# A change to a kernel

A Trainium2 kernel in Tile. Each change is traced through the code before it is run; then its result is given, and at the end why.

## The inputs

From the reference program:

~~~python
kernel_name = 'mk_perceiver_d2_seqx_r4_4dc64f'
~~~

The reference program's inputs, by name, type and shape:

~~~text
x: float32 [16, 64, 256]
ctx_1024: float32 [16, 1601, 256]
L0_xattn_Wq: float32 [256, 256]
L0_xattn_bq: float32 [256]
L0_xattn_Wk: float32 [256, 256]
L0_xattn_bk: float32 [256]
L0_xattn_Wv: float32 [256, 256]
L0_xattn_bv: float32 [256]
L0_attn_in_proj_w: float32 [1024, 256]
L0_attn_in_proj_b: float32 [1024]
L0_attn_conv_w: float32 [512, 1, 4]
L0_attn_conv_b: float32 [512]
L0_attn_x_proj_w: float32 [48, 512]
L0_attn_dt_proj_w: float32 [512, 16]
L0_attn_dt_proj_b: float32 [512]
L0_attn_A_log: float32 [512, 16]
L0_attn_D_param: float32 [512]
L0_attn_out_proj_w: float32 [256, 512]
L0_attn_out_proj_b: float32 [256]
L0_ffn_W_fc: float32 [1024, 256]
L0_ffn_W_proj: float32 [256, 1024]
L1_xattn_Wq: float32 [256, 256]
L1_xattn_bq: float32 [256]
L1_xattn_Wk: float32 [256, 256]
L1_xattn_bk: float32 [256]
L1_xattn_Wv: float32 [256, 256]
L1_xattn_bv: float32 [256]
L1_xattn_Wo: float32 [256, 256]
L1_xattn_bo: float32 [256]
L1_attn_Wq: float32 [256, 256]
L1_attn_bq: float32 [256]
L1_attn_Wk: float32 [256, 256]
L1_attn_bk: float32 [256]
L1_attn_Wv: float32 [256, 256]
L1_attn_bv: float32 [256]
L1_attn_Wo: float32 [256, 256]
L1_attn_bo: float32 [256]
L1_attn_Wtq: float32 [2, 256]
L1_attn_btq: float32 [2]
L1_attn_Wfq: float32 [256, 2]
L1_attn_bfq: float32 [256]
L1_ffn_gate_w: float32 [256, 8]
L1_ffn_gate_b: float32 [8]
L1_ffn_w1: float32 [8, 256, 256]
L1_ffn_b1: float32 [8, 256]
L1_ffn_w2: float32 [8, 256, 256]
L1_ffn_b2: float32 [8, 256]
~~~

## The kernel

This version passes the check below.

~~~python
import math
from contextlib import ExitStack
import numpy as np
import concourse.bass as bass
import concourse.tile as tile
from concourse import mybir
from concourse.masks import make_identity
from concourse._compat import with_exitstack
F32 = mybir.dt.float32
BF16 = mybir.dt.bfloat16
U8 = mybir.dt.uint8
AF = mybir.ActivationFunctionType
ALU = mybir.AluOpType
AX = mybir.AxisListType
PSUM = bass.MemoryType.PSUM
DRAM = bass.MemoryType.DRAM
P = 128
B, L, D = 16, 64, 256
NT = B * L
NTI = NT // P
KC = D // P
LK = 1601
NKB = LK // P
KTAIL = LK - NKB * P
DIN = 512
NE = DIN // P
DST = 16
DTR = 16
DBL = DTR + 2 * DST
DCONV = 4
XP = L + DCONV - 1
DFF = 1024
NF = DFF // P
H, DH = 16, 16
HPC = P // DH
NX = 8
EPS = 1e-5
NEG = -3.0e38
SN = 4
NG = DST // SN
SD = P // SN
SMALL = 0.01
GROUPS = [(0, 1), (1, 2), (3, 2), (5, 2), (7, 1)]
GT = 2 * P
STATES = 3
NSTREAM = 4
@with_exitstack
def kernel_body(ctx: ExitStack, tc: tile.TileContext, a: dict, out: bass.AP):
    nc = tc.nc
    A, V, G = nc.scalar, nc.vector, nc.gpsimd
    cpool = ctx.enter_context(tc.tile_pool(name="const", bufs=1))
    stats = ctx.enter_context(tc.tile_pool(name="stat", bufs=3))
    class Small:
        def __init__(self, key):
            self.key = key
        def tile(self, shape, dtype, tag, name):
            return stats.tile(shape, dtype, tag=f"{tag}_{self.key}", name=name)
    psS = ctx.enter_context(tc.tile_pool(name="psum", bufs=1, space=PSUM))
    dram = ctx.enter_context(tc.tile_pool(name="scratch", bufs=1, space=DRAM))
    def load(pool, name, shape, src, eng=None):
        t = pool.tile(shape, F32, name=name)
        (eng or nc.sync).dma_start(out=t, in_=src)
        return t
    def load_w(pool, name):
        rows, cols = a[name].shape
        return load(
            pool, name, [P, rows // P, cols], a[name].rearrange("(c p) n -> p c n", p=P)
        )
    def load_row(pool, name):
        n = a[name].shape[0]
        return load(pool, name, [P, n], a[name].partition_broadcast(P))
    def sized(pool, tag, k, T, bufs=1):
        t = pool.tile([P, k * GT], F32, tag=tag, name=tag, bufs=bufs)
        return t[:, 0 : k * T].rearrange("p (k t) -> p k t", k=k)
    def rows(t, n):
        return t.unsqueeze(1).to_broadcast([P, n, t.shape[-1]])
    xs = []
    for g, (i0, nt) in enumerate(GROUPS):
        xg = cpool.tile([P, nt, D], F32, name=f"x{g}")
        xs.append(xg)
    def token_tile(i):
        for g, (i0, nt) in enumerate(GROUPS):
            if i0 <= i < i0 + nt:
                return xs[g][:, i - i0 : i - i0 + 1, :]
    def load_x(g):
        i0, nt = GROUPS[g]
        nc.sync.dma_start(
            out=xs[g], in_=a["x"].rearrange("(i p) d -> p i d", p=P)[:, i0 : i0 + nt, :]
        )
    ident = cpool.tile([P, P], F32, name="ident")
    make_identity(nc, ident)
    identb = cpool.tile([P, P], BF16, name="identb")
    G.tensor_copy(identb, ident)
    eye64 = cpool.tile([P, L], F32, name="eye64")
    V.tensor_add(eye64, ident[:, 0:L], ident[:, L:P])
    fold = cpool.tile([P, SD], F32, name="fold")
    V.tensor_add(fold, eye64[:, 0:SD], eye64[:, SD:L])
    ones = cpool.tile([P, P], F32, name="ones")
    G.memset(ones, 1.0)
    halves = cpool.tile([P, P], F32, name="halves")
    G.memset(halves, 0.0)
    G.memset(halves[0:L, 0:L], 1.0)
    G.memset(halves[L:P, L:P], 1.0)
    causal = cpool.tile([P, L], F32, name="causal")
    G.memset(causal, 1.0)
    for r in range(2):
        G.affine_select(
            out=causal[r * L : (r + 1) * L, :],
            in_=causal[r * L : (r + 1) * L, :],
            compare_op=ALU.is_ge,
            fill=0.0,
            base=0,
            pattern=[[-1, L]],
            channel_multiplier=1,
        )
    cneg = cpool.tile([P, L], BF16, name="cneg")
    V.tensor_scalar(cneg, causal, -1.0, -NEG, ALU.add, ALU.mult)
    cneg3 = cpool.tile([P, L], F32, name="cneg3")
    V.tensor_scalar(cneg3, causal, -1.0, -NEG / 3, ALU.add, ALU.mult)
    hmask = cpool.tile([P, HPC], F32, name="hmask")
    G.memset(hmask, 1.0)
    for r in range(2):
        hm = hmask[r * L : (r + 1) * L, :]
        G.affine_select(
            out=hm, in_=hm, compare_op=ALU.is_ge, fill=0.0, base=0,
            pattern=[[-DH // 2, HPC]], channel_multiplier=1,
        )
        G.affine_select(
            out=hm, in_=hm, compare_op=ALU.is_ge, fill=0.0, base=DH // 2 - 1,
            pattern=[[DH // 2, HPC]], channel_multiplier=-1,
        )
    edesc = cpool.tile([P, NX], F32, name="edesc")
    for e in range(NX):
        G.memset(edesc[:, e : e + 1], float(NX - e))
    def const(name, v):
        t = cpool.tile([P, 1], F32, name=name)
        G.memset(t, v)
        return t
    A.preload_act_table_set("natural_log_exp_and_others")
    c_one = const("c_one", 1.0)
    c_mhalf = const("c_mhalf", -0.5)
    c_half = const("c_half", 0.5)
    def layernorm(new, bank, stp, x, nt):
        h = new("h", [P, nt, D])
        hT = new("hT", [P, KC, nt * P])
        mv = stp.tile([P, nt, 2], F32, tag="mv", name="mv")
        for j in range(nt):
            st = stp.tile([P, 6], F32, tag="bst", name="bst")
            V.bn_stats(st, x[:, j, :])
            V.bn_aggr(mv[:, j, :], st)
        rstd = stp.tile([P, nt], F32, tag="rstd", name="rstd")
        G.tensor_scalar(rstd, mv[:, :, 1], EPS, None, ALU.add)
        G.tensor_tensor(rstd, rstd, c_mhalf.to_broadcast([P, nt]), ALU.pow)
        nm = stp.tile([P, nt], F32, tag="nm", name="nm")
        G.tensor_scalar(nm, mv[:, :, 0], -1.0, None, ALU.mult)
        G.tensor_mul(nm, nm, rstd)
        for j in range(nt):
            A.activation(
                h[:, j, :], x[:, j, :], AF.Identity,
                bias=nm[:, j : j + 1], scale=rstd[:, j : j + 1],
            )
        transpose_tok(bank, h, hT, nt)
        return h, hT
    def transpose_tok(bank, src, dst, nt):
        pt = bank("pt_ps", [P, KC, nt * P])
        for c in range(KC):
            for j in range(nt):
                nc.tensor.transpose(
                    pt[:, c, j * P : (j + 1) * P], src[:, j, c * P : (c + 1) * P], ident
                )
        A.copy(dst, pt)
    def mm_T(ps, w, src, oc):
        nk = w.shape[1]
        for kc in range(nk):
            nc.tensor.matmul(
                ps, w[:, kc, oc * P : (oc + 1) * P], src[:, kc, :],
                start=(kc == 0), stop=(kc == nk - 1),
            )
    def mm_tok(ps, srcT, w, j):
        nk = w.shape[1]
        for kc in range(nk):
            nc.tensor.matmul(
                ps, srcT[:, kc, j * P : (j + 1) * P], w[:, kc, :],
                start=(kc == 0), stop=(kc == nk - 1),
            )
    SPLIT = 4
    chunks = [(o, min(512, LK - o)) for o in range(0, LK, 512)]
    blocks = [(j, P if j < NKB else KTAIL) for j in range(NKB + 1)]
    def fold_qk(pool, bank, wq, wk, bq, bk):
        w = {}
        ps = bank("fold_ps", [P, KC, D])
        for c in range(KC):
            mm_tok(ps[:, c, :], wq, wk, c)
        w["wqk"] = pool.tile([P, KC, D], F32, name="wqk")
        A.copy(w["wqk"], ps)
        prod = pool.tile([P, KC], F32, name="bqbk")
        V.tensor_mul(prod, bq, bk)
        ps = bank("foldb_ps", [P, 2 * KC + 1])
        for c in range(KC):
            mm_tok(ps[:, c : c + 1], wk, bq.unsqueeze(2), c)
            mm_tok(ps[:, KC + c : KC + c + 1], wq, bk.unsqueeze(2), c)
        for c in range(KC):
            nc.tensor.matmul(
                ps[:, 2 * KC : 2 * KC + 1], ones, prod[:, c : c + 1],
                start=(c == 0), stop=(c == KC - 1),
            )
        b = pool.tile([P, 2 * KC + 1], F32, name="bqk")
        A.copy(b, ps)
        w["bqk"], w["u"], w["bb"] = b[:, 0:KC], b[:, KC : 2 * KC], b[:, 2 * KC :]
        return w
    def folded_query(w, bank, hT, t, qb):
        ps = bank("qk_ps", [P, D + 1])
        for oc in range(KC):
            mm_T(ps[:, oc * P : (oc + 1) * P], w["wqk"], hT, oc)
        mm_tok(ps[:, D : D + 1], hT, w["u"].unsqueeze(2), 0)
        for oc in range(KC):
            A.activation(
                t[:, oc, :], ps[:, oc * P : (oc + 1) * P], AF.Identity,
                bias=w["bqk"][:, oc : oc + 1],
            )
        A.activation(qb, ps[:, D : D + 1], AF.Identity, bias=w["bb"])
    def l0_loads(pool, psp):
        n = "L0_xattn_"
        wqk = pool.tile([P, 2, KC, D], F32, tag="cT", name="wqk", bufs=7)
        for k, name in enumerate(("WqT", "WkT")):
            nc.sync.dma_start(
                out=wqk[:, k], in_=a[n + name].rearrange("(c p) n -> p c n", p=P)
            )
        bq, bk = (load(pool, n + k, [P, KC], a[n + k]) for k in ("bq", "bk"))
        return fold_qk(
            pool, lambda name, shape: psp.tile(shape, F32, tag="mm", name=name, bufs=2),
            wqk[:, 0], wqk[:, 1], bq, bk,
        )
    def load_ctxT(cp, i):
        t = {}
        for q, (o, n) in enumerate(chunks):
            for r in range(2):
                c = cp.tile([P, KC, n], F32, tag="cT" if n == 512 else "cTt", name="cT",
                            bufs=7 if n == 512 else 2)
                nc.sync.dma_start(out=c, in_=a["ctxT"][2 * i + r, :, :, o : o + n])
                t[r, q] = c
        return t
    def load_ctx(cp, i):
        t = {}
        for j0 in range(0, NKB, SPLIT):
            for r in range(2):
                b = 2 * i + r
                c = cp.tile([P, SPLIT, D], F32, tag="cn", name="cn", bufs=6)
                src = a["ctx"][b, 0 : NKB * P, :].rearrange("(p j) d -> p j d", j=NKB)
                nc.sync.dma_start(out=c, in_=src[:, j0 : j0 + SPLIT, :])
                for j in range(SPLIT):
                    t[r, j0 + j] = c[:, j, :]
        for r in range(2):
            c = cp.tile([KTAIL, D], F32, tag="cnt", name="cnt", bufs=2)
            nc.sync.dma_start(out=c, in_=a["ctx"][2 * i + r, NKB * P :, :])
            t[r, NKB] = c
        return t
    def l0_cross(w, cp, pp, psp, x, i):
        scale = 1.0 / math.sqrt(D)
        q = {}
        stp = Small("c")
        def bank(name, shape):
            return psp.tile(shape, F32, tag="mm", name=name, bufs=2)
        def new(name, shape):
            return pp.tile(shape, F32, tag=name, name=name)
        def query():
            q["cT"] = load_ctxT(cp, i)
            h, hT = layernorm(new, bank, stp, x, 1)
            q["qkT"] = new("qkT", [P, KC, P])
            q["qb"] = stp.tile([P, 1], F32, tag="qb", name="qb")
            folded_query(w, bank, hT, q["qkT"], q["qb"])
        def scores():
            q["cn"] = load_ctx(cp, i)
            pr = q["pr"] = new("pr", [P, LK])
            mx = None
            for k, (o, n) in enumerate(chunks):
                s_ps = psp.tile([P, 512], F32, tag="s", name="s_ps", bufs=2)
                for kc in range(KC):
                    for r in range(2):
                        nc.tensor.matmul(
                            s_ps[r * L : (r + 1) * L, :n],
                            q["qkT"][:, kc, r * L : (r + 1) * L],
                            q["cT"][r, k][:, kc, :],
                            start=(kc == 0), stop=(kc == KC - 1),
                        )
                m = stp.tile([P, 1], F32, tag="xmx", name="xmx")
                V.tensor_tensor_reduce(
                    out=pr[:, o : o + n], in0=s_ps[:, :n],
                    in1=w["zero"].to_broadcast([P, n]), scale=1.0,
                    scalar=NEG if mx is None else mx, op0=ALU.add, op1=ALU.max, accum_out=m,
                )
                mx = m
            nb = stp.tile([P, 1], F32, tag="xnb", name="xnb")
            G.tensor_add(nb, mx, q["qb"])
            G.tensor_sub(nb, q["qb"], nb)
            G.tensor_scalar(nb, nb, scale, None, ALU.mult)
            ssum = stp.tile([P, 1], F32, tag="xsum", name="xsum")
            A.activation(pr, pr, AF.Exp, bias=nb, scale=scale, accum_out=ssum)
            q["rs"] = stp.tile([P, 1], F32, tag="xrs", name="xrs")
            V.reciprocal(q["rs"], ssum)
        def values():
            pr = q["pr"]
            o_ps = psp.tile([P, D], F32, tag="o", name="o_ps", bufs=1)
            for g in range(0, NKB + 1, 4):
                grp = blocks[g : g + 4]
                pt = psp.tile([P, 4, P], F32, tag="tp", name="prT_ps", bufs=1)
                for j, n in grp:
                    nc.tensor.transpose(pt[:n, j % 4, :], pr[:, j * P : j * P + n], ident)
                n = grp[0][1]
                prT = pp.tile([P, 4, P], F32, tag="prT", name="prT", bufs=2)
                A.copy(prT[:n, 0 : len(grp), :], pt[:n, 0 : len(grp), :])
                for j, n in grp:
                    for r in range(2):
                        nc.tensor.matmul(
                            o_ps[r * L : (r + 1) * L, :],
                            prT[:n, j % 4, r * L : (r + 1) * L],
                            q["cn"][r, j],
                            start=(j == 0), stop=(j == NKB),
                        )
            o = pp.tile([P, 1, D], F32, tag="o", name="o", bufs=1)
            A.activation(o[:, 0, :], o_ps, AF.Copy, scale=q["rs"])
            oT = pp.tile([P, KC, P], F32, tag="oT", name="oT", bufs=1)
            transpose_tok(bank, o, oT, 1)
            ps = bank("wv_ps", [P, D])
            mm_tok(ps, oT, w["wv"], 0)
            V.tensor_add(x[:, 0, :], x[:, 0, :], ps)
        return query, scores, values
    def l0_ssm_loads(pool, late):
        w = {}
        n = "L0_attn_"
        w["in_w"] = load_w(pool, n + "in_proj_wT")
        w["in_b"] = load(pool, "in_b", [P, 2 * NE], a[n + "in_proj_b"])
        w["conv_w"] = load(pool, "conv_w", [P, NE, DCONV], a[n + "conv_w"])
        w["conv_b"] = load(pool, "conv_b", [P, NE], a[n + "conv_b"])
        w["xp_w"] = load_w(pool, n + "x_proj_wT")
        w["dt_w"] = load(pool, "dt_w", [DTR, DIN], a[n + "dt_proj_wT"])
        w["dt_b"] = load(pool, "dt_b", [P, NE], a[n + "dt_proj_b"])
        w["am"] = load(late, "A_log", [P, DIN // SD, NG], a[n + "A_log"])
        w["D"] = load(late, "D", [P, NE], a[n + "D_param"])
        w["out_w"] = load_w(late, n + "out_proj_wT")
        w["out_b"] = load_row(late, n + "out_proj_b")
        return w
    def l0_ssm_setup(w, pool, late):
        A.activation(w["am"], w["am"], AF.Exp)
        V.tensor_scalar(w["am"], w["am"], -1.0, None, ALU.mult)
        w["b3"] = pool.tile([P, NE], F32, name="b3")
        V.tensor_mul(w["b3"], w["conv_w"][:, :, DCONV - 1], w["in_b"][:, 0:NE])
        V.tensor_add(w["b3"], w["b3"], w["conv_b"])
        w["xpad"] = []
        for k in range(2):
            t = pool.tile([P, GT // L, XP], F32, name=f"xpad{k}")
            G.memset(t, 0.0)
            w["xpad"].append(t)
        w["decay"] = []
        for k in range(2):
            t = late.tile([P, 4 * GT], F32, name=f"decay{k}")
            G.memset(t, 0.0)
            w["decay"].append(t)
    def l0_ssm_prelude(w, pp, late, banks, g):
        i0, nt = GROUPS[g]
        T, nb = nt * P, 2 * nt
        x = xs[g]
        turns = [0]
        def bank(name, shape):
            turns[0] += 1
            pool, tag = banks[turns[0] % len(banks)]
            return pool.tile(shape, F32, tag=tag, name=name)
        def new(name, shape):
            if len(shape) == 3 and shape[1] == KC:
                return sized(pp, name, KC, T)
            return sized(pp, name, 1, nt * D).rearrange("p o (n d) -> p (o n) d", d=D)
        h, hT = layernorm(new, bank, Small("p"), x, nt)
        G.tensor_add(x, x, rows(w["out_b"], nt))
        ug = sized(late, f"ug{nt}", 2 * NE, T, bufs=nt)
        for oc in range(0, 2 * NE, 2):
            ps = bank("in_ps", [P, 2, T])
            for k in range(2):
                c = oc + k
                mm_T(ps[:, k, :], w["in_w"], hT, c)
                if c >= NE:
                    A.activation(
                        ug[:, c, :], ps[:, k, :], AF.Identity, bias=w["in_b"][:, c : c + 1]
                    )
                    continue
                xp = w["xpad"][c % 2][:, 0:nb, :]
                pv = ps[:, k, :].rearrange("p (b l) -> p b l", l=L)
                A.activation(
                    xp[:, :, DCONV - 1 :], pv, AF.Identity, bias=w["in_b"][:, c : c + 1]
                )
                cv = ug[:, c, :].rearrange("p (b l) -> p b l", l=L)
                A.activation(
                    cv, pv, AF.Identity, bias=w["b3"][:, c : c + 1],
                    scale=w["conv_w"][:, c, DCONV - 1 : DCONV],
                )
                for t in range(DCONV - 1):
                    V.scalar_tensor_tensor(
                        cv, xp[:, :, t : t + L], w["conv_w"][:, c, t : t + 1], cv,
                        ALU.mult, ALU.add,
                    )
        silu = A.activation(ug, ug, AF.Silu)
        with tc.high_priority(), tc.issue_after(silu.ins):
            A.preload_act_table_set("natural_log_exp_and_others")
        s = {"ug": ug}
        dbl = pp.tile([DBL, GT], F32, tag="dbl", name="dbl")[:, 0:T]
        ps = bank("dbl_ps", [DBL, T])
        for kc in range(NE):
            nc.tensor.matmul(
                ps, w["xp_w"][:, kc, :], ug[:, kc, :], start=(kc == 0), stop=(kc == NE - 1)
            )
        A.copy(dbl, ps)
        s["bc"] = dram.tile([2 * DST, T], F32, name=f"d_bc{g}")
        nc.sync.dma_start(out=s["bc"], in_=dbl[DTR:DBL, :])
        s["delta"] = dram.tile([DIN, T], F32, name=f"d_delta{g}")
        s["du"] = dram.tile([DIN, T], F32, name=f"d_du{g}")
        for hf in range(2):
            shp = [P, 2, T]
            ps = bank("dt_ps", shp)
            e = sized(pp, "spe", 2, T)
            vp = sized(pp, "spv", 2, T)
            for k in range(2):
                c = 2 * hf + k
                nc.tensor.matmul(
                    ps[:, k, :], w["dt_w"][:, c * P : (c + 1) * P], dbl[0:DTR, :],
                    start=True, stop=True,
                )
                A.activation(e[:, k, :], ps[:, k, :], AF.Abs, bias=w["dt_b"][:, c : c + 1])
                A.activation(vp[:, k, :], ps[:, k, :], AF.Relu, bias=w["dt_b"][:, c : c + 1])
            A.activation(e, e, AF.Exp, scale=-1.0)
            lg = sized(pp, "spl", 2, T)
            A.activation(lg, e, AF.Ln, bias=c_one)
            du = sized(pp, "spd", 2, T)
            A.activation(du, e, AF.Identity, bias=c_mhalf, scale=1.0 / 3.0)
            mk = pp.tile([P, 2, GT], U8, tag="spm", name="spm")[:, :, 0:T]
            V.tensor_scalar(mk, e, SMALL, None, ALU.is_lt)
            G.tensor_mul(du, du, e)
            V.scalar_tensor_tensor(du, du, 1.0, e, ALU.add, ALU.mult)
            V.copy_predicated(lg, mk, du)
            G.tensor_add(vp, vp, lg)
            V.tensor_mul(du, vp, ug[:, 2 * hf : 2 * hf + 2, :])
            for k, t in (("delta", vp), ("du", du)):
                nc.sync.dma_start(
                    out=s[k].rearrange("(c p) t -> p c t", p=P)[:, 2 * hf : 2 * hf + 2, :],
                    in_=t,
                )
        return s
    turn = [0]
    scratch = []
    def l0_ssm_state(w, pp, s, g):
        i0, nt = GROUPS[g]
        T, nb = nt * P, 2 * nt
        x = xs[g]
        bc = []
        for q in range(2):
            t = sized(pp, f"bc{q}", NG, T)
            for n in range(SN):
                src = s["bc"][q * DST : (q + 1) * DST, :].rearrange(
                    "(m n) t -> n m t", n=SN
                )[n]
                nc.sync.dma_start(
                    out=t[n * SD : (n + 1) * SD, :, :], in_=src.partition_broadcast(SD)
                )
            bc.append(t)
        yg = sized(pp, "yg", NE, T)
        for c in range(NE):
            rep = {}
            for k in ("delta", "du"):
                t = sized(pp, "rep_" + k, 4, T, bufs=2)
                src = s[k][c * P : (c + 1) * P, :].rearrange("(k d) t -> d k t", d=SD)
                for n in range(SN):
                    nc.sync.dma_start(out=t[n * SD : (n + 1) * SD, :, :], in_=src)
                rep[k] = t
            y_ps = psS.tile([P, T], F32, tag="y", name="y_ps")
            for m in range(NG):
                da = w["decay"][turn[0] % 2][:, 0 : 4 * T]
                turn[0] += 1
                dav = da.rearrange("p (b l) -> p b l", l=L)
                for k in range(4):
                    A.activation(
                        dav[:, k * nb : (k + 1) * nb, 1:],
                        rep["delta"][:, k, :].rearrange("p (b l) -> p b l", l=L)[:, :, 1:],
                        AF.Exp,
                        scale=w["am"][:, c * 4 + k, m : m + 1],
                    )
                hs = sized(pp, "hs", 4, T, bufs=2)
                shp = [P, 4, T]
                V.tensor_mul(hs, rep["du"], bc[0][:, m, :].unsqueeze(1).to_broadcast(shp))
                hf = hs.rearrange("p k t -> p (k t)")
                V.tensor_tensor_scan(hf, da, hf, 0.0, ALU.mult, ALU.add)
                V.tensor_mul(hs, hs, bc[1][:, m, :].unsqueeze(1).to_broadcast(shp))
                with tc.high_priority(10**6):
                    for k in range(4):
                        nc.tensor.matmul(
                            y_ps[k * SD : (k + 1) * SD, :], fold, hs[:, k, :],
                            start=(m == 0), stop=(m == NG - 1),
                        )
            V.scalar_tensor_tensor(
                yg[:, c, :], s["ug"][:, c, :], w["D"][:, c : c + 1], y_ps, ALU.mult, ALU.add
            )
            G.tensor_mul(yg[:, c, :], yg[:, c, :], s["ug"][:, NE + c, :])
        ps = psS.tile([P, nt, D], F32, tag="y", name="so_ps")
        for j in range(nt):
            mm_tok(ps[:, j, :], yg, w["out_w"], j)
        V.tensor_add(x, x, ps)
    class Stream:
        def __init__(self, pool, psp, k):
            self.pool, self.k, self.turn = pool, k, 0
            self.banks = [(psp, f"bank{k}", 1 if k == NSTREAM - 1 else 2)]
            self.small = Small(k)
        def new(self, name, shape):
            big = math.prod(shape[1:]) > D
            return self.pool.tile(
                shape, F32, tag=f"{'b' if big else 'a'}{self.k}", name=name,
                bufs=3 if big else 7,
            )
        def bank(self, name, shape):
            self.turn += 1
            pool, tag, bufs = self.banks[self.turn % len(self.banks)]
            return pool.tile(shape, F32, tag=tag, name=name, bufs=bufs)
    def l0_ffn(w, st, i0):
        nt = 1
        T = nt * P
        x = token_tile(i0)
        h, hT = layernorm(st.new, st.bank, st.small, x, nt)
        f = st.pool.tile([P, NF, T], F32, tag="f", name="f")
        for oc in range(0, NF, 2):
            ps = st.bank("fc_ps", [P, 2, T])
            for k in range(2):
                mm_T(ps[:, k, :], w["fc"], hT, oc + k)
            A.activation(f[:, oc : oc + 2, :], ps, AF.Relu)
            A.activation(f[:, oc : oc + 2, :], f[:, oc : oc + 2, :], AF.Square)
        ps = st.bank("pj_ps", [P, nt, D])
        for j in range(nt):
            mm_tok(ps[:, j, :], f, w["proj"], j)
        shp = [P, nt, D]
        y = st.new("y", shp)
        A.copy(y, ps)
        total = st.new("total", shp)
        V.tensor_scalar(total, y, 1.0, None, ALU.is_gt)
        mem = y
        for s in range(1, 5):
            q = st.new("q", shp)
            V.scalar_tensor_tensor(q, mem, 1.0, y, ALU.is_gt, ALU.subtract)
            nm = st.new("mem", shp)
            V.scalar_tensor_tensor(nm, mem, 0.9, q, ALU.mult, ALU.subtract)
            mem = nm
            V.scalar_tensor_tensor(total, mem, 1.0, total, ALU.is_gt, ALU.add)
        V.scalar_tensor_tensor(x, total, 0.2, x, ALU.mult, ALU.add)
    def swapped(st, t, name):
        o = st.new(name, t.shape)
        for r in range(2):
            A.copy(o[r * L : (r + 1) * L], t[(1 - r) * L : (2 - r) * L])
        return o
    def l1_cross_keys(w, st, i0):
        nt = 1
        T, nb = nt * P, 2 * nt
        tshp = [P, KC, T]
        cT = st.new("c64", tshp)
        nc.sync.dma_start(out=cT, in_=a["c64T"][:, :, i0 * P : i0 * P + T])
        ps = st.bank("v_ps", [P, nt, D])
        for j in range(nt):
            mm_tok(ps[:, j, :], cT, w["wv"], j)
        v = st.new("v1", [P, nt, D])
        A.copy(v, ps)
        vb = w["vb"][st.k]
        for r in range(2):
            for hp in range(2):
                s = v[r * L : (r + 1) * L].rearrange("p i (j h d) -> p i j h d", h=2, d=DH)
                d = vb[hp * L : (hp + 1) * L, 0:nb].rearrange(
                    "p (i r) j h d -> p r i j h d", r=2
                )
                G.tensor_copy(d[:, r, :, :, hp, :], s[:, :, :, hp, :])
        kT = st.new("kT1", tshp)
        ps = st.bank("k_ps", tshp)
        for oc in range(KC):
            mm_T(ps[:, oc, :], w["wk"], cT, oc)
            A.activation(
                kT[:, oc, :], ps[:, oc, :], AF.Identity, bias=w["bk"][:, oc : oc + 1]
            )
        ku = st.new("ku", tshp)
        for t, tab in ((ku, "sin"), (kT, "cos")):
            G.tensor_mul(
                t.rearrange("p c (b l) -> p (c b) l", l=L),
                kT.rearrange("p c (b l) -> p (c b) l", l=L),
                w[tab][:, 0, :].unsqueeze(1).to_broadcast([P, KC * nb, L]),
            )
        G.tensor_add(kT, kT, swapped(st, ku, "ks"))
        return kT, vb
    def l1_cross(w, st, i0, keys):
        nt = 1
        T, nb = nt * P, 2 * nt
        kT, vb = keys
        x = token_tile(i0)
        stp = st.small
        h, hT = layernorm(st.new, st.bank, st.small, x, nt)
        G.tensor_add(x, x, rows(w["bo"], nt))
        qT = st.new("qT1", [P, KC, T])
        qu = st.new("qu", [P, KC, T])
        ps = st.bank("q_ps", [P, KC, T])
        for oc in range(KC):
            mm_T(ps[:, oc, :], w["wq"], hT, oc)
            for t, tab in ((qT, "cos"), (qu, "sin")):
                V.scalar_tensor_tensor(
                    t[:, oc, :].rearrange("p (b l) -> p b l", l=L),
                    ps[:, oc, :].rearrange("p (b l) -> p b l", l=L),
                    w["bq"][:, oc : oc + 1],
                    w[tab][:, 1, :].unsqueeze(1).to_broadcast([P, nb, L]),
                    ALU.add, ALU.mult,
                )
        V.tensor_add(qT, qT, swapped(st, qu, "qs"))
        pTs, su = {}, {}
        def scores(i, c):
            if c == 0:
                su[i] = stp.tile([P, H], F32, tag="wsu", name="wsu")
            s_ps = st.bank("s1_ps", [P, HPC, L])
            nc.tensor.matmul(
                s_ps, identb, cneg.unsqueeze(1).to_broadcast([P, HPC, L]),
                start=True, stop=False,
            )
            for r in range(2):
                tok = slice((2 * i + r) * L, (2 * i + r + 1) * L)
                ke = st.new("ke", [P, HPC, L])
                G.tensor_mul(
                    ke,
                    kT[:, c, tok].unsqueeze(1).to_broadcast([P, HPC, L]),
                    hmask.unsqueeze(2).to_broadcast([P, HPC, L]),
                )
                nc.tensor.matmul(
                    s_ps[r * L : (r + 1) * L], qT[:, c, tok], ke, start=False, stop=True
                )
            nmx = stp.tile([P, HPC], F32, tag="wmx", name="wmx")
            V.tensor_reduce(nmx, s_ps, AX.X, ALU.max, negate=True)
            sm = st.new("sm", [P, HPC, L])
            for k in range(HPC):
                A.activation(
                    sm[:, k, :], s_ps[:, k, :], AF.Exp, bias=nmx[:, k : k + 1],
                    accum_out=su[i][:, c * HPC + k : c * HPC + k + 1],
                )
            pTs[i, c] = sm
        def transposed(i, c):
            smf = pTs[i, c].rearrange("p h k -> p (h k)")
            pt = st.bank("p1_ps", [P, 4, P])
            for j in range(4):
                nc.tensor.transpose(pt[:, j, :], smf[:, j * P : (j + 1) * P], ident)
            pT = st.new("pT", [P, 4, P])
            A.copy(pT, pt)
            pTs[i, c] = pT
        def output(i):
            rs = stp.tile([P, H], F32, tag="wrs", name="wrs")
            V.reciprocal(rs, su[i])
            o_ps = st.bank("o1_ps", [P, H, DH])
            for j in range(H // 2):
                for r in range(2):
                    nc.tensor.matmul(
                        o_ps[r * L : (r + 1) * L, 2 * j : 2 * j + 2, :],
                        pTs[i, j // 4][:, j % 4, r * L : (r + 1) * L],
                        vb[:, 2 * i + r, j],
                        start=True, stop=True,
                    )
            o = st.new("o1", [P, 1, D])
            V.tensor_mul(
                o[:, 0, :].rearrange("p (h d) -> p h d", d=DH), o_ps,
                rs.unsqueeze(2).to_broadcast([P, H, DH]),
            )
            oT = st.new("oT1", [P, KC, P])
            transpose_tok(st.bank, o, oT, 1)
            ps = st.bank("f1_ps", [P, D])
            mm_tok(ps, oT, w["wo"], 0)
            V.tensor_add(x[:, i, :], x[:, i, :], ps)
        todo = [(i, c) for i in range(nt) for c in range(KC)]
        for n, (i, c) in enumerate(todo):
            scores(i, c)
            if n > 0:
                transposed(*todo[n - 1])
                if todo[n - 1][1] == KC - 1:
                    output(todo[n - 1][0])
        transposed(*todo[-1])
        output(nt - 1)
    def l1_self(w, st, i0):
        nt = 1
        T, nb = nt * P, 2 * nt
        x = token_tile(i0)
        stp = st.small
        bshp = [P, nt, L]
        tshp = [P, KC, T]
        h, hT = layernorm(st.new, st.bank, st.small, x, nt)
        G.tensor_add(x, x, h)
        ps = st.bank("qp_ps", [P, 2, nt, L])
        for m in range(2):
            for kc in range(KC):
                for r in range(2):
                    nc.tensor.matmul(
                        ps[r * L : (r + 1) * L, m],
                        w["wrep"][:, kc, m, :],
                        hT[:, kc, :].rearrange("p (i r k) -> p r i k", r=2, k=L)[:, r],
                        start=(kc == 0), stop=(kc == KC - 1),
                    )
        qpj = st.new("qpj", [P, 2, nt, L])
        for m in range(2):
            A.activation(qpj[:, m], ps[:, m], AF.Identity, bias=w["btq"][:, m : m + 1])
        qT = st.new("qT2", tshp)
        qb = stp.tile([P, 1], F32, tag="sqb", name="sqb")
        folded_query(w, st.bank, hT, qT, qb)
        shp = [P, 2 * nt, L]
        qpf = qpj.rearrange("p m i k -> p (m i) k")
        diff = st.new("diff", [P, 2, nt, L])
        difff = diff.rearrange("p m i k -> p (m i) k")
        V.tensor_mul(difff, qpf, eye64.unsqueeze(1).to_broadcast(shp))
        qpi = stp.tile([P, 2, nt], F32, tag="qpi", name="qpi")
        qif = qpi.rearrange("p m i -> p (m i)")
        V.tensor_reduce(qif, difff, AX.X, ALU.add)
        G.tensor_sub(difff, qpf, qif.unsqueeze(2).to_broadcast(shp))
        sq = st.new("sq", [P, 2, nt, L])
        A.activation(sq, diff, AF.Square)
        dist = st.new("dist", bshp)
        G.tensor_add(dist, sq[:, 0], sq[:, 1])
        def batch_sum(s, m, name):
            ps = st.bank(name, [P, nt])
            nc.tensor.matmul(ps, m, s, start=True, stop=True)
            return ps
        sums = stp.tile([P, 2, nt], F32, tag="sums", name="sums")
        V.tensor_reduce(sums[:, 0], dist, AX.X, ALU.add)
        nmean = stp.tile([P, nt], F32, tag="dmean", name="dmean")
        A.activation(
            nmean, batch_sum(sums[:, 0], halves, "bs1_ps"), AF.Copy, scale=-1.0 / (L * L)
        )
        for i in range(nt):
            A.activation(
                sq[:, 0, i], dist[:, i], AF.Square, bias=nmean[:, i : i + 1],
                accum_out=sums[:, 1, i : i + 1],
            )
        thr = stp.tile([P, nt], F32, tag="dthr", name="dthr")
        A.activation(
            thr, batch_sum(sums[:, 1], halves, "bs2_ps"), AF.Copy, scale=1.0 / (L * L - 1)
        )
        G.tensor_tensor(thr, thr, c_half.to_broadcast([P, nt]), ALU.pow)
        G.tensor_scalar(thr, thr, 1.25, None, ALU.mult)
        G.tensor_sub(thr, thr, nmean)
        bad = diff[:, 1]
        A.activation(bad, bad, AF.Abs, scale=4096.0)
        V.scalar_tensor_tensor(bad, bad, 1e-37, diff[:, 0], ALU.max, ALU.is_le)
        for i in range(nt):
            V.scalar_tensor_tensor(
                bad[:, i], dist[:, i], thr[:, i : i + 1], bad[:, i], ALU.is_gt, ALU.add
            )
        V.scalar_tensor_tensor(
            bad, bad, NEG / 3, cneg3.unsqueeze(1).to_broadcast(bshp), ALU.mult, ALU.add
        )
        r3 = stp.tile([P, nt, 3], F32, tag="r3", name="r3")
        G.memset(r3, 1.0)
        qsq = stp.tile([P, 2, nt], F32, tag="qsq", name="qsq")
        G.tensor_mul(qsq, qpi, qpi)
        rn = stp.tile([P, nt], F32, tag="rn", name="rn")
        G.tensor_add(rn, qsq[:, 0], qsq[:, 1])
        G.tensor_scalar(rn, rn, 1e-24, None, ALU.max)
        G.tensor_tensor(rn, rn, c_mhalf.to_broadcast([P, nt]), ALU.pow)
        for m in range(2):
            G.tensor_mul(r3[:, :, m], qpi[:, m], rn)
        r3T = st.new("r3T", [3, nt, P])
        pt = st.bank("r3_ps", [P, nt, P])
        for j in range(nt):
            nc.tensor.transpose(pt[:3, j, :], r3[:, j, :], ident)
        A.copy(r3T, pt[:3])
        s_ps = st.bank("s2_ps", bshp)
        for i in range(nt):
            for c in range(KC):
                for r in range(2):
                    tok = slice((2 * i + r) * L, (2 * i + r + 1) * L)
                    nc.tensor.matmul(
                        s_ps[r * L : (r + 1) * L, i, :], qT[:, c, tok], hT[:, c, tok],
                        start=(c == 0), stop=(c == KC - 1),
                    )
        sm = st.new("sm2", bshp)
        V.scalar_tensor_tensor(sm, s_ps, qb, bad, ALU.add, ALU.add)
        nmx = stp.tile([P, nt], F32, tag="smx", name="smx")
        V.tensor_reduce(nmx, sm, AX.X, ALU.max, negate=True)
        scale = 1.0 / math.sqrt(D)
        G.tensor_scalar(nmx, nmx, scale, None, ALU.mult)
        su = stp.tile([P, nt], F32, tag="ssu", name="ssu")
        for i in range(nt):
            A.activation(
                sm[:, i], sm[:, i], AF.Exp, bias=nmx[:, i : i + 1], scale=scale,
                accum_out=su[:, i : i + 1],
            )
        rs = stp.tile([P, nt], F32, tag="srs", name="srs")
        V.reciprocal(rs, su)
        pb = w["pb"][st.k]
        for r in range(2):
            hf = slice(r * L, (r + 1) * L)
            G.tensor_mul(
                pb[hf, 0:nt, hf], sm[hf], rs[hf].unsqueeze(2).to_broadcast([L, nt, L])
            )
        pbT = st.new("pbT", [P, nt, P])
        pt = st.bank("pb_ps", [P, nt, P])
        for j in range(nt):
            nc.tensor.transpose(pt[:, j, :], pb[:, j, :], ident)
        A.copy(pbT, pt)
        cxT = st.new("cxT", tshp)
        ps = st.bank("cx_ps", tshp)
        for c in range(KC):
            for i in range(nt):
                nc.tensor.matmul(
                    ps[:, c, i * P : (i + 1) * P], h[:, i, c * P : (c + 1) * P], pbT[:, i, :],
                    start=True, stop=True,
                )
        A.copy(cxT, ps)
        ps = st.bank("f2_ps", [P, nt, D])
        for j in range(nt):
            for c in range(KC):
                nc.tensor.matmul(
                    ps[:, j, :], cxT[:, c, j * P : (j + 1) * P], w["wvo"][:, c, :],
                    start=(c == 0), stop=False,
                )
            nc.tensor.matmul(ps[:, j, :], r3T[:, j, :], w["f3"], start=False, stop=True)
        V.tensor_add(x, x, ps)
    def l1_moe(w, st, i0):
        nt = 1
        T = nt * P
        stp = st.small
        x = token_tile(i0)
        h, hT = layernorm(st.new, st.bank, st.small, x, nt)
        shp = [P, nt, NX]
        g_ps = st.bank("g_ps", shp)
        for i in range(nt):
            for kc in range(KC):
                nc.tensor.matmul(
                    g_ps[:, i, :], hT[:, kc, i * P : (i + 1) * P], w["gate_w"][:, kc, :],
                    start=(kc == 0), stop=(kc == KC - 1),
                )
        s = stp.tile(shp, F32, tag="gs", name="gs")
        V.tensor_add(s, g_ps, rows(w["gate_b"], nt))
        ed = edesc.unsqueeze(1).to_broadcast(shp)
        def first_best(src, tag):
            m = stp.tile([P, nt], F32, tag="m" + tag, name="m" + tag)
            V.tensor_reduce(m, src, AX.X, ALU.max)
            oh = stp.tile(shp, F32, tag="oh" + tag, name="oh" + tag)
            V.tensor_tensor(oh, src, m.unsqueeze(2).to_broadcast(shp), ALU.is_equal)
            V.tensor_mul(oh, oh, ed)
            V.tensor_reduce(m, oh, AX.X, ALU.max)
            V.tensor_tensor(oh, ed, m.unsqueeze(2).to_broadcast(shp), ALU.is_equal)
            return oh
        oh1 = first_best(s, "1")
        s2 = stp.tile(shp, F32, tag="s2", name="s2")
        V.scalar_tensor_tensor(s2, oh1, NEG, s, ALU.mult, ALU.add)
        oh2 = first_best(s2, "2")
        comb = stp.tile(shp, F32, tag="comb", name="comb")
        V.tensor_add(comb, oh1, oh2)
        V.tensor_mul(comb, comb, s)
        cbT = st.new("cbT", [NX, nt, P])
        pt = st.bank("cb_ps", [P, nt, P])
        for j in range(nt):
            nc.tensor.transpose(pt[:NX, j, :], comb[:, j, :], ident)
        A.copy(cbT, pt[:NX])
        ps = st.bank("b2_ps", [P, nt, D])
        for j in range(nt):
            nc.tensor.matmul(ps[:, j, :], cbT[:, j, :], w["b2"], start=True, stop=True)
        V.tensor_add(x, x, ps)
        hes = {}
        def hidden(e):
            we = []
            for k in ("w1", "w2"):
                t = st.pool.tile([P, KC, D], F32, tag="expert", name=k, bufs=4)
                nc.sync.dma_start(
                    out=t, in_=a["L1_ffn_" + k][e].rearrange("(c p) n -> p c n", p=P)
                )
                we.append(t)
            he = st.new("he", [P, KC, T])
            ps = st.bank("he_ps", [P, KC, T])
            for oc in range(KC):
                mm_T(ps[:, oc, :], we[0], hT, oc)
                A.activation(
                    he[:, oc, :], ps[:, oc, :], AF.Relu,
                    bias=w["b1"][:, e * KC + oc : e * KC + oc + 1],
                )
            hes[e] = he, we[1]
        def expert_out(e):
            he, w2 = hes.pop(e)
            ps = st.bank("eo_ps", [P, nt, D])
            for j in range(nt):
                mm_tok(ps[:, j, :], he, w2, j)
                V.scalar_tensor_tensor(
                    x[:, j, :], ps[:, j, :], comb[:, j, e : e + 1], x[:, j, :],
                    ALU.mult, ALU.add,
                )
        hidden(0)
        for e in range(NX):
            if e + 1 < NX:
                hidden(e + 1)
            expert_out(e)
        nc.sync.dma_start(
            out=out.rearrange("(i p) d -> p i d", p=P)[:, i0 : i0 + nt, :], in_=x
        )
    sp = ctx.enter_context(tc.tile_pool(name="ssm", bufs=1))
    with tc.tile_pool(name="c0", bufs=1, side="right") as wp, tc.tile_pool(
        name="c0w", bufs=2, side="right"
    ) as pp, tc.tile_pool(name="prel", bufs=1, side="right") as pre, tc.tile_pool(
        name="c0ps", bufs=1, space=PSUM
    ) as psp:
        load_x(0)
        w0 = l0_loads(wp, psp)
        w0["zero"] = wp.tile([P, 1], F32, name="zero")
        G.memset(w0["zero"], 0.0)
        parts = []
        for g, (i0, nt) in enumerate(GROUPS):
            for j in range(nt):
                parts.append(l0_cross(w0, wp, pp, psp, xs[g][:, j : j + 1, :], i0 + j))
        parts[0][0]()
        parts[0][1]()
        w0["wv"] = load_w(wp, "L0_xattn_Wv")
        bv = load_row(wp, "L0_xattn_bv")
        for g in range(1, len(GROUPS)):
            load_x(g)
        parts[1][0]()
        ws = l0_ssm_loads(pre, sp)
        l0_ssm_setup(ws, pre, sp)
        banks = [(psp, "p"), (psS, "y")]
        for g, (i0, nt) in enumerate(GROUPS):
            for i in range(i0, i0 + nt):
                if i + 1 < NTI:
                    parts[i + 1][1]()
                parts[i][2]()
                if i + 2 < NTI:
                    parts[i + 2][0]()
            with tc.high_priority(3 * 10**5):
                G.tensor_add(xs[g], xs[g], rows(bv, nt))
            with tc.high_priority(2 * 10**5):
                s = l0_ssm_prelude(ws, pre, sp, banks[: 2 if g == 0 else 1], g)
            scratch.append(s)
            if g < STATES:
                with tc.high_priority(10**5):
                    l0_ssm_state(ws, sp, s, g)
    wp = ctx.enter_context(tc.tile_pool(name="late", bufs=1, side="right"))
    pp = ctx.enter_context(tc.tile_pool(name="latew", bufs=1, side="right"))
    psD = ctx.enter_context(tc.tile_pool(name="psD", bufs=1, space=PSUM))
    streams = [Stream(pp, psD, k) for k in range(NSTREAM)]
    wf = {"fc": load_w(wp, "L0_ffn_W_fcT"), "proj": load_w(wp, "L0_ffn_W_projT")}
    n = "L1_xattn_"
    wx = {k: load_w(wp, f"{n}W{k[1:]}T") for k in ("wq", "wk", "wv", "wo")}
    wx |= {k: load(wp, n + k, [P, KC], a[n + k]) for k in ("bq", "bk")}
    wx |= {k: load(wp, k, [P, 2, L], a["rope_" + k]) for k in ("cos", "sin")}
    wx["vb"] = [wp.tile([P, 2, H // 2, 2, DH], F32, name=f"vb{k}") for k in range(NSTREAM)]
    for t in wx["vb"]:
        G.memset(t, 0.0)
    wx["bo"] = load_row(wp, n + "bo")
    bvx = load(wp, n + "bv", [P, KC], a[n + "bv"])
    bvr = streams[0].new("bvr", [P, KC, P])
    G.tensor_copy(bvr, bvx.unsqueeze(2).to_broadcast([P, KC, P]))
    ps = streams[0].bank("bo_ps", [P, D])
    mm_tok(ps, bvr, wx["wo"], 0)
    V.tensor_add(wx["bo"], wx["bo"], ps)
    n = "L1_attn_"
    raw = {}
    for k in ("Wq", "Wk", "Wv", "WoT"):
        raw[k] = pp.tile([P, KC, D], F32, tag="expert", name=k, bufs=4)
        nc.sync.dma_start(out=raw[k], in_=a[n + k].rearrange("(c p) n -> p c n", p=P))
    bq, bk, bv = (load(wp, n + k, [P, KC], a[n + k]) for k in ("bq", "bk", "bv"))
    wa = fold_qk(wp, streams[2].bank, raw["Wq"], raw["Wk"], bq, bk)
    wa["wvo"] = wp.tile([P, KC, D], F32, name="wvo")
    ps = streams[2].bank("wvo_ps", [P, KC, D])
    for c in range(KC):
        mm_tok(ps[:, c, :], raw["Wv"], raw["WoT"], c)
    A.copy(wa["wvo"], ps)
    wtq = load_w(wp, n + "WtqT")
    wa["wrep"] = wp.tile([P, KC, 2, L], F32, name="wrep")
    G.tensor_copy(wa["wrep"], wtq.unsqueeze(3).to_broadcast([P, KC, 2, L]))
    wa["btq"] = load_row(wp, n + "btq")
    fq = streams[0].new("fq", [3, D])
    nc.sync.dma_start(out=fq[0:2, :], in_=a[n + "WfqT"])
    nc.sync.dma_start(out=fq[2:3, :], in_=a[n + "bfq"])
    bo3 = streams[0].new("bo3", [3, D])
    G.memset(bo3, 0.0)
    nc.sync.dma_start(out=bo3[2:3, :], in_=a[n + "bo"])
    bv3 = wp.tile([P, KC, 3], F32, name="bv3")
    G.memset(bv3, 0.0)
    G.tensor_copy(bv3[:, :, 2], bv)
    ps = streams[1].bank("f3_ps", [3, D])
    for c in range(KC):
        nc.tensor.matmul(
            ps, bv3[:, c, :], raw["WoT"][:, c, :], start=(c == 0), stop=(c == KC - 1)
        )
    V.tensor_add(bo3, bo3, ps)
    wa["f3"] = wp.tile([3, D], F32, name="f3")
    V.scalar_tensor_tensor(wa["f3"], fq, 0.1, bo3, ALU.mult, ALU.add)
    wa["pb"] = [wp.tile([P, 1, P], F32, name=f"pb{k}") for k in range(NSTREAM)]
    for t in wa["pb"]:
        G.memset(t, 0.0)
    n = "L1_ffn_"
    wm = {
        "gate_w": load_w(wp, n + "gate_w"),
        "gate_b": load_row(wp, n + "gate_b"),
        "b1": load(wp, "b1", [P, NX * KC], a[n + "b1"]),
        "b2": load(wp, "b2", [NX, D], a[n + "b2"]),
    }
    for g, (i0, nt) in enumerate(GROUPS):
        if g >= STATES:
            with tc.high_priority(10**5):
                l0_ssm_state(ws, sp, scratch[g], g)
    for i in range(NTI):
        st = streams[i % NSTREAM]
        if i == NTI - 1:
            st.banks.append((psS, "y", 1))
        keys = l1_cross_keys(wx, st, i)
        l0_ffn(wf, st, i)
        l1_cross(wx, st, i, keys)
        l1_self(wa, st, i)
        l1_moe(wm, st, i)
def _columns(v):
    v = v.reshape((v.shape[0] // P, P) + v.shape[1:])
    return v.swapaxes(0, 1)
def _arrange(i):
    ctx = i["ctx_1024"]
    n = {"x": i["x"].reshape(NT, D), "ctx": ctx}
    main = ctx[:, : NKB * P].reshape(B, P, NKB, KC, P).transpose(0, 4, 3, 2, 1)
    tail = ctx[:, NKB * P :].reshape(B, KTAIL, KC, P).transpose(0, 3, 2, 1)
    n["ctxT"] = np.concatenate([main.reshape(B, P, KC, NKB * P), tail], axis=3)
    n["c64T"] = ctx[:, :L].reshape(NT, KC, P).transpose(2, 1, 0)
    n["L0_xattn_Wv"] = i["L0_xattn_Wv"]
    for k in ("Wq", "Wk"):
        n[f"L0_xattn_{k}T"] = i["L0_xattn_" + k].T
    n["L0_xattn_bv"] = i["L0_xattn_bv"]
    for k in ("L0_xattn_bq", "L0_xattn_bk", "L0_attn_in_proj_b", "L0_attn_conv_b",
              "L0_attn_dt_proj_b", "L0_attn_D_param", "L1_attn_bq", "L1_attn_bk", "L1_attn_bv",
              "L1_xattn_bv"):
        n[k] = _columns(i[k])
    n["L0_attn_A_log"] = (
        i["L0_attn_A_log"].reshape(DIN // SD, SD, NG, SN).transpose(3, 1, 0, 2)
        .reshape(P, DIN // SD, NG)
    )
    n["L0_attn_conv_w"] = _columns(i["L0_attn_conv_w"].reshape(DIN, DCONV))
    for k in ("L0_attn_in_proj_w", "L0_attn_x_proj_w", "L0_attn_dt_proj_w", "L0_attn_out_proj_w",
              "L0_ffn_W_fc", "L0_ffn_W_proj", "L1_xattn_Wv", "L1_xattn_Wo", "L1_attn_Wo",
              "L1_attn_Wtq", "L1_attn_Wfq"):
        n[k + "T"] = i[k].T
    order = np.arange(D).reshape(KC, HPC, 2, DH // 2).swapaxes(1, 2).reshape(D)
    for k in "qk":
        n[f"L1_xattn_W{k}T"] = i[f"L1_xattn_W{k}"][order].T
        n[f"L1_xattn_b{k}"] = _columns(i[f"L1_xattn_b{k}"][order])
    for k in ("L0_attn_out_proj_b", "L1_xattn_bo", "L1_attn_btq", "L1_attn_Wq", "L1_attn_Wk",
              "L1_attn_Wv", "L1_ffn_gate_w", "L1_ffn_gate_b", "L1_ffn_w1",
              "L1_ffn_w2", "L1_ffn_b2"):
        n[k] = i[k]
    for k in ("L1_attn_bfq", "L1_attn_bo"):
        n[k] = i[k].reshape(1, D)
    n["L1_ffn_b1"] = _columns(i["L1_ffn_b1"].reshape(NX * D))
    half = DH // 2
    inv = np.float32(1.0) / np.float32(10000.0) ** (
        np.arange(half, dtype=np.float32) / np.float32(half)
    )
    ang = np.arange(L).astype(np.float32)[None, :] * inv[np.arange(P) % half][:, None]
    sign = np.where(np.arange(P) < P // 2, 1, -1).astype(np.float32)[:, None]
    for k, t in (("cos", np.cos(ang)), ("sin", np.sin(ang) * sign)):
        t = t.astype(np.float32)
        n["rope_" + k] = np.stack([t, t * np.float32(0.25)], axis=1)
    return {k: np.ascontiguousarray(v) for k, v in n.items()}
def kernel(**inputs):
    import concourse.bacc as bacc
    from concourse.bass_utils import run_bass_kernel_spmd
    given = _arrange({k: np.asarray(v) for k, v in inputs.items()})
    nc = bacc.Bacc("TRN2", target_bir_lowering=False, num_devices=1)
    arrays, aps = {}, {}
    for name, v in given.items():
        arrays[f"in_{name}"] = v
        aps[name] = nc.dram_tensor(
            f"in_{name}", v.shape, mybir.dt.from_np(v.dtype), kind="ExternalInput"
        ).ap()
    out = nc.dram_tensor("out_0", (NT, D), F32, kind="ExternalOutput").ap()
    with tile.TileContext(nc, schedule_with_timeline_sim=True) as tc:
        kernel_body(tc, aps, out)
    r = run_bass_kernel_spmd(nc, [arrays], core_ids=[0])
    return r.results[0]["out_0"].reshape(B, L, D)
~~~

## The check

Each version is built for the chip and then run in the instruction-level simulator with its race detector on. The run must end, and the outputs must be finite and agree with the reference within bounds. A version can fail by a data race, a semaphore race, a deadlock, NaN or inf, wrong values, a read of memory that it has not written, or a refusal by the build. The simulator fills memory that was never written with NaN and refuses most reads of bytes that still belong to an earlier tile. Tile gives a tile its slot at its first write; tiles of one tag take their slots in the order in which the code first writes them, while other ready work may be reordered; a deadlock over slots is found when the kernel is built. The race detector takes semaphore waits and drains, with what follows from them, as order. Queue order serves between TensorE's matmuls and transposes, except in the row-tile case below; on another engine it does not order a compute instruction's write after an earlier compute instruction's read, whatever the distance. It also counts as data races, when nothing orders them, two engines on one PSUM bank and 32-partition quadrant, reads included; two matmuls from different row tiles of one tiling mode into one bank and quadrant; and two Pool instructions in which different Q7 cores both read or both write the same 16 partitions, the cores being counted from each operand's start partition. A wait on an engine's compute instruction covers its earlier compute instructions. Most reads of SBUF or PSUM bytes last written under another tensor's name are refused, padding included.

## Change 1, to the kernel above

~~~diff
--- before.py
+++ after.py
@@ -43,7 +43,8 @@
 GROUPS = [(0, 1), (1, 2), (3, 2), (5, 2), (7, 1)]
 GT = 2 * P
 STATES = 3
-NSTREAM = 4
+CB = 4
+NSTREAM = 3
 @with_exitstack
 def kernel_body(ctx: ExitStack, tc: tile.TileContext, a: dict, out: bass.AP):
     nc = tc.nc
@@ -221,7 +222,7 @@
         A.activation(qb, ps[:, D : D + 1], AF.Identity, bias=w["bb"])
     def l0_loads(pool, psp):
         n = "L0_xattn_"
-        wqk = pool.tile([P, 2, KC, D], F32, tag="cT", name="wqk", bufs=7)
+        wqk = pool.tile([P, 2, KC, D], F32, tag="cT", name="wqk", bufs=CB)
         for k, name in enumerate(("WqT", "WkT")):
             nc.sync.dma_start(
                 out=wqk[:, k], in_=a[n + name].rearrange("(c p) n -> p c n", p=P)
@@ -236,7 +237,7 @@
         for q, (o, n) in enumerate(chunks):
             for r in range(2):
                 c = cp.tile([P, KC, n], F32, tag="cT" if n == 512 else "cTt", name="cT",
-                            bufs=7 if n == 512 else 2)
+                            bufs=CB if n == 512 else 2)
                 nc.sync.dma_start(out=c, in_=a["ctxT"][2 * i + r, :, :, o : o + n])
                 t[r, q] = c
         return t
@@ -245,7 +246,7 @@
         for j0 in range(0, NKB, SPLIT):
             for r in range(2):
                 b = 2 * i + r
-                c = cp.tile([P, SPLIT, D], F32, tag="cn", name="cn", bufs=6)
+                c = cp.tile([P, SPLIT, D], F32, tag="cn", name="cn", bufs=CB)
                 src = a["ctx"][b, 0 : NKB * P, :].rearrange("(p j) d -> p j d", j=NKB)
                 nc.sync.dma_start(out=c, in_=src[:, j0 : j0 + SPLIT, :])
                 for j in range(SPLIT):
@@ -504,13 +505,13 @@
     class Stream:
         def __init__(self, pool, psp, k):
             self.pool, self.k, self.turn = pool, k, 0
-            self.banks = [(psp, f"bank{k}", 1 if k == NSTREAM - 1 else 2)]
+            self.banks = [(psp, f"bank{k}", 2)]
             self.small = Small(k)
         def new(self, name, shape):
             big = math.prod(shape[1:]) > D
             return self.pool.tile(
                 shape, F32, tag=f"{'b' if big else 'a'}{self.k}", name=name,
-                bufs=3 if big else 7,
+                bufs=3 if big else 5,
             )
         def bank(self, name, shape):
             self.turn += 1
@@ -890,11 +891,10 @@
             out=out.rearrange("(i p) d -> p i d", p=P)[:, i0 : i0 + nt, :], in_=x
         )
     sp = ctx.enter_context(tc.tile_pool(name="ssm", bufs=1))
+    pre = ctx.enter_context(tc.tile_pool(name="prel", bufs=1))
     with tc.tile_pool(name="c0", bufs=1, side="right") as wp, tc.tile_pool(
         name="c0w", bufs=2, side="right"
-    ) as pp, tc.tile_pool(name="prel", bufs=1, side="right") as pre, tc.tile_pool(
-        name="c0ps", bufs=1, space=PSUM
-    ) as psp:
+    ) as pp, tc.tile_pool(name="c0ps", bufs=1, space=PSUM) as psp:
         load_x(0)
         w0 = l0_loads(wp, psp)
         w0["zero"] = wp.tile([P, 1], F32, name="zero")
@@ -907,17 +907,19 @@
         parts[0][1]()
         w0["wv"] = load_w(wp, "L0_xattn_Wv")
         bv = load_row(wp, "L0_xattn_bv")
+        parts[0][2]()
         for g in range(1, len(GROUPS)):
             load_x(g)
         parts[1][0]()
         ws = l0_ssm_loads(pre, sp)
         l0_ssm_setup(ws, pre, sp)
-        banks = [(psp, "p"), (psS, "y")]
+        banks = [(psS, "p"), (psS, "y")]
         for g, (i0, nt) in enumerate(GROUPS):
             for i in range(i0, i0 + nt):
                 if i + 1 < NTI:
                     parts[i + 1][1]()
-                parts[i][2]()
+                if i > 0:
+                    parts[i][2]()
                 if i + 2 < NTI:
                     parts[i + 2][0]()
             with tc.high_priority(3 * 10**5):
~~~

### Trace

1. The diff, hunk by hunk.
 - Constants: `CB = 4`, `NSTREAM = 3`.
 - `wqk` and `load_ctxT`: tag `cT` goes from 7 slots to 4.
 - `load_ctx`: tag `cn` goes from 6 slots to 4.
 - `Stream.__init__`: every stream gets 2 PSUM banks. `Stream.new`: the small tags `a0..a2` go from 7 slots to 5, and the `b` tags stay at 3.
 - Pool `prel` moves to the left side and lives to the end.
 - `parts[0][2]()` is hoisted ahead of `parts[1][0]()`, and the loop skips it at i = 0.
 - The prelude's tag `p` moves from `c0ps` to `psS`.

2. PSUM banks. In the first phase `psS` holds `y` and `p`, 2 banks. `c0ps` holds `mm` 2, `s` 2, `o` 1 and `tp` 1, so 6. The sum is 8. In the late phase `psD` holds 3 × 2 = 6, plus 2, again 8. The largest `p` tile is `in_ps` `[P, 2, 256]`, 2048 bytes, one bank. The Trainium skill's PSUM page gives 8 banks of 2 KiB, so this fits exactly. Since `psS` stays open, its bank is not reused by `psD`.

3. SBUF in the late phase, where `prel` now stays allocated. Bytes per partition, padding small tiles to 32:
 - const: x 8192, masks and identities 2976, together 11168.
 - stat: 864 × 3 slots × 3 streams = 7776, plus `c` 864 and `p` 384, together 9024.
 - ssm: `bc` 8192, `yg` 4096, `rep` 16384, `hs` 8192, `decay` 8192, `ug1` 8192, `ug2` 16384, `out_w` 4096, the rest 1312, together 75040.
 - prel: weights 11200, `xpad` 2176, `h` and `hT` 4096, `dbl` 1024, four `sp*` 8192, `spm` 512, together 27200.
 - late: `fc`, `proj` and the four `wx` 24576, `vb` 6144, the rest 11264, together 41984.
 - latew: (5 × 1024 + 3 × 2048) × 3 = 33792, `f` 4096, `expert` 8192, together 46080.
 The total is 210496. The skill's SBUF page leaves about 208 KiB, 212992 bytes, so about 2.4 KiB remains. No refusal for space follows.

4. Tag `cT`. `chunks` has three pieces of 512 and one of 65, so each `load_ctxT` writes 6 `cT` tiles into 4 slots. Does the fifth load wait on something behind it? It waits for the readers of the first `cT` tile of the part, the chunk 0 matmuls. Those need `qkT` and an `s` bank, neither of which depends on chunk 2. They run over `kc` and `r` of chunk 0 only, and then chunk 0's two slots come free. The blocked load precedes those matmuls in the code, but other ready work may pass it. `wqk` is 4096 bytes like the others and is freed by `fold_qk`. No cycle here.

5. Tag `cn`. `NKB` = 12 with `SPLIT` = 4 gives 6 `cn` tiles per part in 4 slots. The fifth and sixth wait for the first two, read by group 0 of `values`. That group needs only `pr`, `tp`, `prT` and `o_ps`. Then j = 8..11 loads. The loads of part i+1 stand before `parts[i][2]()` in the code, but `scores(i+1)` computes from `cT`, not `cn`, and `values(i)` does not read them. No cycle here.

6. The hoisted `parts[0][2]()`. It reads `w0["wv"]`, loaded two lines earlier, and adds to `xs[0]`, loaded by `load_x(0)`. `if i > 0` stops a second run. For i = 1..7 the loop calls `parts[i][2]()` once each, and queries run 0, 1, then 2..7. Nothing is missed or doubled.

7. Stream tag `a` with 5 slots. `big = math.prod(shape[1:]) > D` puts every tile of 256 or fewer elements into `a`. In `l1_cross_keys` the order is `c64`, `v1`, `kT1`, `ku`, `ks`, all 256 elements. `c64` and `v1` are finished after the matmuls and the `vb` copies, and `ku` and `ks` after the last add. So four or fewer are needed at once, and `kT1` remains alive for `l1_cross`. Slots held on leaving: 1.

8. `l0_ffn` on the same stream follows at once. `h` and `hT` come and go: `h` is released by the transposes and `hT` by the `mm_T` calls. Then `y` and `total`, both `[P, 1, 256]`, take slots: `kT1`, `y`, `total`, three held.
 - s = 1: `q` is the fourth. `nm` (named `mem`) is the fifth; it reads `y` and `q`. After it `q` is free. Held: `kT1`, `y`, `total`, mem1.
 - s = 2: `V.scalar_tensor_tensor(q, mem, 1.0, y, ALU.is_gt, ALU.subtract)` takes the fifth slot. Then `V.scalar_tensor_tensor(nm, mem, 0.9, q, ALU.mult, ALU.subtract)` must first-write mem2 while it reads mem1 and q2. `y` is still read by `q` at s = 3 and 4, and `total` by every later sum.
 The live set is `kT1`, `y`, `total`, mem1, q2, and mem2 would be the sixth. With 7 slots it fitted; with 5 it does not.

9. Can any of the five be released by reordering? q2 and mem1 have this very write of mem2 as a reader, so they cannot go before it. `y` and `total` are needed by steps that follow from mem2. Only `kT1` is left. Its readers are the four `G.tensor_mul(ke, kT[:, c, tok]...)` of `scores`. `ke` has 8 × 64 = 512 elements, so it goes to tag `b` with 3 slots. The order of first writes in `b` is ke(c0,r0), ke(c0,r1), sm(c0), ke(c1,r0), ke(c1,r1). The last two read `kT[:, 1]`, and must come after sm(c0). sm(c0) is an exp of scores from `qT`, an `a` tile of `l1_cross`, which comes from `layernorm(x)`. Tag order puts that tile after all the `a` tiles of `l0_ffn`, and `x` is also written only by its closing add. So releasing `kT1` needs mem2, and mem2 needs a slot: a closed cycle.

10. Could `kT1` take its slot later than mem2? No: tiles of one tag are first written in code order, and `keys = l1_cross_keys(wx, st, i)` precedes `l0_ffn(wf, st, i)`. The cycle already closes for i = 0 on stream 0, where `bvr`, `fq` and `bo3` are set-up tiles with finite uses.

11. A second place, `l1_self`. `h` lives to `cx_ps`, `hT` and `qT2` to `s2_ps`, and `diff` (through `bad`) to `sm2`. `sq` is the fifth once `qpj` is freed by the subtraction. `dist`, reading `sq[:, 0]` and `sq[:, 1]`, is the sixth. `s2_ps` could run early and free `qT2` and `hT`, since its matmuls do not need `dist`, so this place can resolve itself. It is not needed for the verdict.

12. Weighing. PSUM, SBUF, `cT`, `cn` and the hoisted call all close. The `a` tag in `l0_ffn` needs six slots of five on every schedule, and no order of the other work frees one. The scheduler meets it while building, before any simulated value exists. The forecast is a deadlock over slots at the second membrane step of `l0_ffn`.

Verdict before the run: it deadlocks (chance of passing: 3 in 100).

### Result

The version deadlocked.

~~~text
DeadlockException: Deadlock detected!
Tile w1_3983 (needed by I-3984, InstDMACopy from kernel.py::863) is waiting for a slot of tag 'expert' of pool 'latew' (bufs=4); all of that tag's slots are held by w1_3955, w1_3967, w2_3957, w2_3969.
Tile mem_3664 (needed by I-3665, InstTensorScalarPtr from kernel.py::545) is waiting for a slot of tag 'a0' of pool 'latew' (bufs=5); all of that tag's slots are held by kT1_3583, mem_3659, q_3662, total_3655, y_3653.
Tile mem_4176 (needed by I-4177, InstTensorScalarPtr from kernel.py::545) is waiting for a slot of tag 'a1' of pool 'latew' (bufs=5); all of that tag's slots are held by kT1_4095, mem_4171, q_4174, total_4167, y_4165.
Tile mem_4688 (needed by I-4689, InstTensorScalarPtr from kernel.py::545) is waiting for a slot of tag 'a2' of pool 'latew' (bufs=5); all of that tag's slots are held by kT1_4607, mem_4683, q_4686, total_4679, y_4677.
If the tiles on a line above must be live at the same time, raise bufs= for their tag or give some of them another tag.
  line 1068, in kernel: with tile.TileContext(nc, schedule_with_timeline_sim=True) as tc:
~~~

## Trying a fix

Steps 8 and 9 found it: `mem_3664` waits on `a0` (5), held by `kT1_3583`, `mem_3659`, `q_3662`, `total_3655`, `y_3653`. Step 11's `dist` is a sixth tile too: its `bs1_ps` precedes `s2_ps` in bank order, so `hT` and `qT2` stay. Both places need one tile fewer.

~~~diff
--- before.py
+++ after.py
@@ -542,7 +542,6 @@
             q = st.new("q", shp)
             V.scalar_tensor_tensor(q, mem, 1.0, y, ALU.is_gt, ALU.subtract)
-            nm = st.new("mem", shp)
-            V.scalar_tensor_tensor(nm, mem, 0.9, q, ALU.mult, ALU.subtract)
-            mem = nm
+            V.scalar_tensor_tensor(q, mem, 0.9, q, ALU.mult, ALU.subtract)
+            mem = q
             V.scalar_tensor_tensor(total, mem, 1.0, total, ALU.is_gt, ALU.add)
         V.scalar_tensor_tensor(x, total, 0.2, x, ALU.mult, ALU.add)
@@ -713,6 +712,6 @@
         sq = st.new("sq", [P, 2, nt, L])
         A.activation(sq, diff, AF.Square)
-        dist = st.new("dist", bshp)
-        G.tensor_add(dist, sq[:, 0], sq[:, 1])
+        dist = sq[:, 0]
+        G.tensor_add(dist, dist, sq[:, 1])
         def batch_sum(s, m, name):
             ps = st.bank(name, [P, nt])
@@ -727,5 +726,5 @@
         for i in range(nt):
             A.activation(
-                sq[:, 0, i], dist[:, i], AF.Square, bias=nmean[:, i : i + 1],
+                sq[:, 1, i], dist[:, i], AF.Square, bias=nmean[:, i : i + 1],
                 accum_out=sums[:, 1, i : i + 1],
             )
~~~

The membrane step now peaks at `kT1`, `y`, `total`, the old `mem` and `q`: five. `l1_self` peaks at `h`, `hT`, `qT2`, `diff` and `sq`, and `r3T` follows `sq`'s last reader. The discarded squares go to `sq[:, 1]`, so `dist` survives. Elementwise in-place writes keep the values, and no pool grows. The remaining risk is a race that the deadlock hid, which weighs less than the closed slot counts. Chance of passing: 86 in 100.

The patched version passed the check.

The pass confirms five slots of `a{k}` suffice and that the pools, sized as before, fit. It does not test the two `dist` hunks apart from the `mem` hunk, so that second deadlock rests on counting; the patched version was not run on a chip. The patch cures the fault; `sq` is held longer. By the same count, calling `l1_cross_keys` after `l0_ffn` would also mend the first place, but not the second; no run tried it.

## Why change 1 failed

The deciding rule, tag order at first write, is stated with the check; the slot counts come from the code. It closes the second place as well: a PSUM tile cannot pass an earlier one of its tag, even when its own inputs are ready. The first kernel has the same lines and was protected by 7 slots. The `expert` line is likely a consequence, since `hidden` waits for a later `hT`.

On a chip. The build stops while the instructions are being ordered, so no program exists and nothing reaches a chip.

The trace in hindsight. Steps 8 and 9 decided it. Step 11 is false where it says "`s2_ps` could run early and free `qT2` and `hT`", and "this place can resolve itself" falls with it. On a stream with one bank tag, the `bs1_ps` ahead of `s2_ps` needs `sums`, which is reduced from `dist`. The last i also has the `y` bank, but its two tags alternate, so `s2_ps` shares a tag with `bs2_ps`, two turns earlier, and `bs2_ps` needs `dist` as well. No run met this second deadlock alone; the patched version has no `dist` tile. The SBUF sum of step 3, 210496, recounts correctly. The patched version, with the same pools and banks, passed, so space and the PSUM count hold.

To carry over. When a change lowers `bufs` of a tag shared by many short-lived names, count the live tiles at the worst write, including ones held across calls. Before trusting an early release, check the code order of every tag its reader needs, PSUM banks included.
